# A change to a kernel

A Trainium2 kernel in Tile for eight cores. Each change is traced through the code before it is run; then its result is given, and at the end why.

## The inputs

From the reference program:

~~~python
kernel_name = 'mk_seq_postln_d1_jaxref_r8_0f6d5a'
~~~

The reference program's inputs, by name, type and shape, before any split over the cores:

~~~text
L0_attn_x: bfloat16 [2, 1024, 512]
L0_attn_Wq: bfloat16 [512, 512]
L0_attn_Wk: bfloat16 [512, 128]
L0_attn_Wv: bfloat16 [512, 128]
L0_attn_Wo: bfloat16 [512, 512]
L0_ffn_gate_w: bfloat16 [16, 512]
L0_ffn_w_gate_up: bfloat16 [16, 256, 512]
L0_ffn_w_down: bfloat16 [16, 512, 128]
L0_ffn_shared_w_gate_up: bfloat16 [1024, 512]
L0_ffn_shared_w_down: bfloat16 [512, 512]
~~~

## The kernel

This version passes the check below.

~~~python
import numpy as np
import ml_dtypes
from contextlib import ExitStack
import concourse.bass as bass
from concourse import mybir
BF = mybir.dt.bfloat16
F16 = mybir.dt.float16
F32 = mybir.dt.float32
E = mybir.EngineType
ACTF = mybir.ActivationFunctionType
ALU = mybir.AluOpType
PSUM = bass.MemoryType.PSUM
ALL = ("core_a", "core_b", "hbm")
GROUPS = [list(range(8))]
S = 1024
PE_MASK = (0,)
D = 512
EPS = 1e-5
def input_shard_spec():
    return {
        "L0_attn_x": ("core_a", None, None),
        "L0_ffn_w_gate_up": (ALL, None, None),
        "L0_ffn_w_down": (ALL, None, None),
        "L0_ffn_shared_w_gate_up": (ALL, None),
        "L0_ffn_shared_w_down": (ALL, None),
    }
def _tables():
    inv = 1.0 / 10000.0 ** (np.arange(0, 16, 2, dtype=np.float64) / 16)
    ang = np.arange(S, dtype=np.float64)[None, :] * inv[:, None]
    cos, sin = np.cos(ang), np.sin(ang)
    tab = np.zeros((32, S), np.float64)
    for d in range(16):
        tab[d] = cos[d // 2]
        tab[16 + d] = sin[d // 2] * (1.0 if d % 2 == 0 else -1.0)
    tab = np.tile(tab, (4, 1)).astype(np.float16)
    p = np.arange(128)[:, None]
    i = np.arange(32)[None, :]
    per = []
    for c in range(4):
        keep = p <= 4 * i + c
        mask = np.concatenate([np.where(keep, 0.0, -1e30), keep], 1).astype(ml_dtypes.bfloat16).view(np.float16)
        per.append(np.concatenate([tab[:, 256 * c : 256 * c + 256], tab[:, c::4], mask], 1))
    ident = np.eye(128)
    perm = np.zeros((128, 128))
    for j in range(4):
        for d in range(16):
            perm[32 * j + d, 32 * j + d] = 1
            perm[32 * j + 16 + (d ^ 1), 32 * j + d] = 1
            perm[32 * j + (d ^ 1), 32 * j + 16 + d] = 1
            perm[32 * j + 16 + d, 32 * j + 16 + d] = 1
    cst = np.concatenate([ident, perm], 1).astype(ml_dtypes.bfloat16)
    return np.ascontiguousarray(np.stack(per)), cst
def kernel(tc, ins, outs):
    nc = tc.nc
    x, Wq, Wk, Wv, Wo = (ins["L0_attn_" + n] for n in ("x", "Wq", "Wk", "Wv", "Wo"))
    gate_w, wgu, wd, sgu, sd = (
        ins["L0_ffn_" + n] for n in ("gate_w", "w_gate_up", "w_down", "shared_w_gate_up", "shared_w_down")
    )
    out = outs[0]
    per, cst = _tables()
    per_d = nc.inline_tensor(per, name="per_c")
    cst_d = nc.inline_tensor(cst, name="cst_c")
    pid = nc.partition_id()
    c = pid % 4
    ab = pid // 4
    with ExitStack() as st:
        const = st.enter_context(tc.tile_pool(name="const", bufs=1))
        att = st.enter_context(tc.tile_pool(name="att", bufs=1))
        early = st.enter_context(tc.tile_pool(name="early", bufs=1))
        first_cm = tc.tile_pool(name="first", bufs=1, reuse_waits="tile")
        first = first_cm.__enter__()
        misc = st.enter_context(tc.tile_pool(name="misc", bufs=2, space=PSUM))
        ybank = st.enter_context(tc.tile_pool(name="ybank", bufs=1, space=PSUM))
        start_cm = tc.tile_pool(name="start", bufs=5, space=PSUM, reuse_waits="tile")
        startp = start_cm.__enter__()
        st.enter_context(tc.manual_schedule(engines={E.PE, E.Pool, E.DVE, E.Activation}))
        def mt(shape, dt=F32):
            return misc.tile(shape, dt, tag="m", name="m")
        def ps_tile(shape, dt=F32):
            return startp.tile(shape, dt, tag="p", name="p")
        kg = [const.tile([128, 8, 256], F16, name=f"kg{G}") for G in range(2)]
        vg = const.tile([128, 8, 256], F16, name="vg")
        gs = const.tile([128, 8, 768], BF, name="gs")
        ge = [const.tile([128, 8, 1536], BF, name=f"ge{e}") for e in range(2)]
        every = [const.tile([128, 8, D], BF, name="ev0")] + [
            const.tile([128, 8, D // 2], BF, name=f"ev{h}") for h in (1, 2)
        ]
        shared = [kg[0], vg, kg[1], gs, *ge, *every]
        cc = st.enter_context(
            tc.collective(replica_groups=GROUPS, shared_outs=[t[:] for t in shared], sems=9)
        )
        def allgather(n, src):
            dst = shared[n]
            inc = cc.remote_dma_broadcast_einops(
                dst[:], src, remote_sem=cc.sems[n], repeat="R p f -> S p R f"
            )
            cc.wait_inc(cc.sems[n], inc, acquire=[dst[:]])
        cs = const.tile([128, 256], BF, name="cs")
        nc.scalar.dma_start(out=cs[:], in_=cst_d[:, :])
        ident, perm = cs[:, 0:128], cs[:, 128:256]
        wk = first.tile([128, 4, 128], BF, name="wk")
        nc.scalar.dma_start(out=wk[:], in_=Wk[:, :].rearrange("(k p) n -> p k n", p=128))
        xk = first.tile([128, 2, D], BF, name="xk")
        nc.sync.dma_start(
            out=xk[:], in_=x[0, :, :].rearrange("(c b p) h -> c p b h", c=4, p=128)[bass.ds(c, 1)].squeeze(0)
        )
        wv = first.tile([128, 4, 128], BF, name="wv")
        nc.sync.dma_start(out=wv[:], in_=Wv[:, :].rearrange("(k p) n -> p k n", p=128))
        pc = const.tile([128, 576], F16, name="pc")
        nc.sync.dma_start(out=pc[:], in_=per_d[:, :, :][bass.ds(c, 1)].squeeze(0))
        m01 = pc[:, 544:576].bitcast(BF)
        tk, tq, mk = pc[:, 0:256], pc[:, 256:512], pc[:, 512:544].bitcast(BF)
        wq = first.tile([128, 4, 512], BF, name="wq")
        nc.sync.dma_start(out=wq[:], in_=Wq[:, :].rearrange("(k p) n -> p k n", p=128))
        xo = const.tile([128, 2, D], BF, name="xo")
        nc.sync.dma_start(
            out=xo[:], in_=x[0, :, :].rearrange("(t p c) h -> c p t h", c=4, p=128)[bass.ds(c, 1)].squeeze(0)
        )
        sgu_n = early.tile([128, D], BF, name="sgu_n")
        nc.sync.dma_start(out=sgu_n[:], in_=sgu[:, :])
        sd_n = early.tile([64, D], BF, name="sd_n")
        nc.sync.dma_start(out=sd_n[:], in_=sd[:, :])
        zz = const.tile([128, 512], BF, name="zz")
        nc.vector.memset(zz[:], 0.0)
        pw = const.tile([128, 1], F32, name="pw")
        nc.gpsimd.memset(pw[:], -0.5)
        vaug = const.tile([128, 8, 8, 32], F16, name="vaug")
        nc.gpsimd.memset(vaug[:], 1.0)
        KT = [att.tile([128, 4, S], F16, name=f"KT{G}") for G in range(2)]
        QT = [att.tile([128, 4, 256], F16, name=f"QT{G}") for G in range(2)]
        ptz = {off: att.tile([128, 16, 128], BF, name=f"ptz{off}") for off in (32, 64, 96)}
        for G in range(2):
            nc.vector.memset(KT[G][:].rearrange("p j k -> p (j k)").bitcast(F32), 0.0)
        for off in ptz:
            nc.gpsimd.memset(ptz[off][:, :, 0:off], 0.0)
        idf = const.tile([128, 128], F32, name="idf")
        nc.vector.tensor_copy(idf[:], ident)
        ident16 = const.tile([128, 128], F16, name="ident16")
        nc.vector.tensor_copy(ident16[:], ident)
        def spin(n, alloc=ps_tile, w=256):
            ps = alloc([128, 512])
            for _ in range(n):
                nc.tensor.matmul(ps[:, 0:w], zz[:, 0:128], zz[:, 0:w], start=True, stop=True)
        spin(9, w=512)
        wkd = first.tile([128, 32, 2, 16], BF, name="wkd")
        wqd = first.tile([128, 32, 2, 16, 4], BF, name="wqd")
        wkd_v = wkd[:].rearrange("p (k G j) s d -> p k G (j s d)", k=4, G=2)
        wqd_v = wqd[:].rearrange("p (k G j) s d e -> p k G e (j s d)", k=4, G=2)
        for s_, eng in ((0, nc.vector.tensor_copy), (1, nc.scalar.copy)):
            eng(wkd[:, :, s_, :], wk[:].rearrange("p k (g d) -> p (k g) d", d=16))
        wqd_g = wqd[:].rearrange("p (k G j) s d e -> p G s k j d e", k=4, G=2)
        wq_g = wq[:].rearrange("p k (G j e d) -> p G k j d e", G=2, j=4, e=4)
        def dup_q(eng, G, s_):
            for k in range(4):
                eng(wqd_g[:, G, s_, k], wq_g[:, G, k])
        def xposes(dst, src):
            for b, eng in ((0, nc.vector.tensor_copy), (1, nc.scalar.copy)):
                ps = ps_tile([128, 4, 128], BF)
                for k in range(4):
                    nc.tensor.transpose(ps[:, k, :], src[:, b, 128 * k : 128 * k + 128], ident)
                eng(dst[:, :, 128 * b : 128 * b + 128], ps[:])
        xkT = first.tile([128, 4, 256], BF, name="xkT")
        xposes(xkT, xk)
        spin(4)
        kab = first.tile([128, 2, 256], F16, name="kab")
        for G in range(2):
            ps = ps_tile([128, 256])
            for k in range(4):
                nc.tensor.matmul(ps[:], wkd_v[:, k, G], xkT[:, k, :], start=k == 0, stop=k == 3)
            nc.vector.tensor_mul(kab[:, G], ps[:], tk)
        psv = ps_tile([128, 2, 128])
        for b in range(2):
            for k in range(4):
                nc.tensor.matmul(
                    psv[:, b, :], xkT[:, k, 128 * b : 128 * b + 128], wv[:, k, :], start=k == 0, stop=k == 3
                )
        km = [first.tile([128, 256], F16, name=f"km{G}") for G in range(2)]
        vm = first.tile([128, 256], F16, name="vm")
        for G, eng in ((0, nc.vector.tensor_copy), (1, nc.scalar.copy)):
            ps = ps_tile([128, 256])
            nc.tensor.matmul(ps[:], perm, kab[:, G], start=True, stop=True)
            if G == 1:
                nc.scalar.copy(vm[:], psv[:].rearrange("p b n -> p (b n)"))
            eng(km[G][:], ps[:])
        allgather(0, km[0][:])
        allgather(1, vm[:])
        allgather(2, km[1][:])
        dup_q(nc.vector.tensor_copy, 0, 0)
        dup_q(nc.scalar.copy, 0, 1)
        xoT = first.tile([128, 4, 256], BF, name="xoT")
        spin(8)
        xposes(xoT, xo)
        dup_q(nc.vector.tensor_copy, 1, 0)
        dup_q(nc.scalar.copy, 1, 1)
        gu_n = early.tile([128, 4, D], BF, name="gu_n")
        nc.scalar.dma_start(out=gu_n[:], in_=wgu[:, :, :].rearrange("e (b p) h -> p (e b) h", p=128))
        wd_n = early.tile([128, 8, 128], BF, name="wd_n")
        nc.scalar.dma_start(out=wd_n[:], in_=wd[:, :, :].rearrange("e (b p) i -> p (e b) i", p=128))
        gw_n = early.tile([16, D], BF, name="gw_n")
        nc.scalar.dma_start(out=gw_n[:], in_=gate_w[:, :])
        wo = const.tile([128, 4, D], BF, name="wo")
        nc.scalar.dma_start(out=wo[:], in_=Wo[:, :].rearrange("(k p) n -> p k n", p=128))
        def keys(G, eng, js):
            src = kg[G][:].rearrange("p (a r) f -> p a r f", a=2)
            for j in js:
                rows = slice(32 * j, 32 * j + 32)
                eng(
                    KT[G][rows, j, :].rearrange("p (r t) -> p r t", r=4),
                    src[rows, bass.ds(ab, 1)].squeeze(1),
                )
        def queries(G, alloc):
            for e2 in range(2):
                ps = alloc([128, 2, 256])
                for e in range(2):
                    for k in range(4):
                        nc.tensor.matmul(
                            ps[:, e, :], wqd_v[:, k, G, 2 * e2 + e], xoT[:, k, :], start=k == 0, stop=k == 3
                        )
                    if e == 0:
                        yield
                nc.vector.tensor_mul(
                    QT[G][:, 2 * e2 : 2 * e2 + 2, :], ps[:], tq.unsqueeze(1).to_broadcast([128, 2, 256])
                )
                yield
        keys(0, nc.vector.tensor_copy, (0, 1))
        keys(0, nc.gpsimd.tensor_copy, (2,))
        keys(0, nc.scalar.copy, (3,))
        for _ in queries(0, ps_tile):
            pass
        vgb = vg[:].rearrange("p (a r) f -> p a r f", a=2)[:, bass.ds(ab, 1)].squeeze(1)
        vgb = vgb.rearrange("p r (b g d) -> p (r b) g d", b=2, g=8)
        nc.vector.tensor_copy(vaug[:, :, :, 0:16], vgb)
        me = [early.tile([128, 1536], BF, name=f"me{e}") for e in range(2)]
        gT = const.tile([128, 4, 16], F32, name="gT")
        def expert_chunks():
            ms = early.tile([128, 768], BF, name="ms")
            ps = mt([128, 768], BF)
            for k in range(4):
                nc.tensor.transpose(ps[:, 128 * k : 128 * k + 128], sgu_n[:, 128 * k : 128 * k + 128], ident)
            for s in range(4):
                nc.tensor.transpose(
                    ps[:, 512 + 64 * s : 576 + 64 * s], sd_n[:, 128 * s : 128 * s + 128], ident[0:64, 0:64]
                )
            nc.vector.tensor_copy(ms[:], ps[:])
            allgather(3, ms[:])
            yield
            for e in range(2):
                ps = mt([128, 4, 2, 128], BF)
                for k in range(4):
                    for b in range(2):
                        nc.tensor.transpose(ps[:, k, b, :], gu_n[:, 2 * e + b, 128 * k : 128 * k + 128], ident)
                    if k == 1:
                        yield
                nc.vector.tensor_copy(me[e][:, 0:1024], ps[:].rearrange("p k b i -> p (k b i)"))
                yield
                ps = mt([128, 512], BF)
                for b in range(4):
                    nc.tensor.transpose(ps[:, 128 * b : 128 * b + 128], wd_n[:, 4 * e + b, :], ident)
                nc.vector.tensor_copy(me[e][:, 1024:1536], ps[:])
                allgather(4 + e, me[e][:])
                yield
            ps = mt([128, 4, 16], BF)
            for k in range(4):
                nc.tensor.transpose(ps[:, k, :], gw_n[:, 128 * k : 128 * k + 128], ident[0:16, 0:16])
            nc.vector.tensor_copy(gT[:], ps[:])
            yield
        sgu_g = gs[:, :, 0:512].rearrange("p r (k i) -> p r k i", k=4)
        sd_g = gs[:, :, 512:768].rearrange("p r (s h) -> p s r h", s=4)
        gu_g = [g[:, :, 0:1024].rearrange("p r (k i) -> p r k i", k=4) for g in ge]
        wd_g = [g[:, :, 1024:1536] for g in ge]
        start_cm.__exit__(None, None, None)
        def units(half):
            if half == 0:
                return [(half, G, kbs) for G in range(2) for kbs in ((0,), (1,), (2, 3))]
            return [(half, G, kbs) for G in range(2) for kbs in ((0,), (1,), (2,), (3,), (4,), (5,), (6, 7))]
        on = [att.tile([128, 2, 16, 16], F16, name=f"on{h}") for h in range(2)]
        class Attn:
            def __init__(self, spool, pvpool):
                self.spool, self.pvpool = spool, pvpool
                self.pts = {}
            @staticmethod
            def geom(u):
                half, G, kbs = u
                pos = 0
                for kb in kbs:
                    off = max(0, 32 * kb - 128 * half)
                    yield kb, off, 128 - off, 32 * kb >= 128 * half, pos
                    pos += 4 * (128 - off)
            def scores(self, u, jp):
                half, G, kbs = u
                sp = self.spool.tile([128, 2, 512], F32, name="sp")
                def cols(a, pos, n):
                    return sp[:, a, pos : pos + 4 * n].rearrange("p (e n) -> p e n", e=4)
                blocks = list(self.geom(u))
                for a in range(2):
                    todo = [(kb, off, n, diag, pos, m) for m in (0, 1) for kb, off, n, diag, pos in blocks if not m or (diag and half in PE_MASK)]
                    for x_, (kb, off, n, diag, pos, m) in enumerate(todo):
                        flags = dict(start=x_ == 0, stop=x_ == len(todo) - 1)
                        if m:
                            nc.tensor.matmul(
                                cols(a, pos, n)[:, :, 0:32], ident, mk.unsqueeze(1).to_broadcast([128, 4, 32]), **flags
                            )
                        else:
                            nc.tensor.matmul(
                                cols(a, pos, n),
                                KT[G][:, 2 * jp + a, 128 * kb : 128 * kb + 128],
                                QT[G][:, :, 128 * half + off : 128 * half + 128],
                                **flags,
                            )
                for kb, off, n, diag, pos in self.geom(u):
                    w = pos + 4 * n
                    if jp == 0:
                        self.pts[u, kb] = ptz[off] if off else att.tile([128, 16, 128], BF, name="pt", tag="pt", bufs=3)
                    nc.scalar.activation(
                        self.pts[u, kb][:, 8 * jp : 8 * jp + 8, off:128].rearrange("p (a e) n -> p a e n", a=2),
                        sp[:, :, pos:w].rearrange("p a (e n) -> p a e n", e=4),
                        ACTF.Exp,
                        scale=0.25,
                    )
            def values(self, u):
                half, G, kbs = u
                if kbs[0] == 0:
                    self.pv = self.pvpool.tile([128, 16, 32], F32, name="pv")
                last = kbs[-1] == (3 if half == 0 else 7)
                for kb, off, n, diag, pos in self.geom(u):
                    pt = self.pts[u, kb]
                    if diag and half not in PE_MASK:
                        d = pt[:, :, off : off + 32]
                        nc.vector.tensor_mul(d, d, m01.unsqueeze(1).to_broadcast([128, 16, 32]))
                    for j in range(4):
                        for e in range(4):
                            nc.tensor.matmul(
                                self.pv[:, 4 * j + e, 0:17],
                                pt[:, 4 * j + e, :],
                                vaug[:, kb, 4 * G + j, 0:17],
                                start=kb == 0 and j == 0 and e == 0,
                                stop=last and kb == kbs[-1] and j == 3 and e == 3,
                            )
                if last:
                    rs = att.tile([128, 16], F32, name="rs", bufs=2)
                    nc.vector.reciprocal(rs[:], self.pv[:, :, 16])
                    nc.vector.tensor_mul(
                        on[half][:, G], self.pv[:, :, 0:16], rs[:].unsqueeze(2).to_broadcast([128, 16, 16])
                    )
        def layernorm(dst, src, lo=0, hi=None):
            stt = work.tile([128, 6], F32, name="stt")
            nc.vector.bn_stats(stt[:], src)
            mv = work.tile([128, 2], F32, name="mv")
            nc.vector.bn_aggr(mv[:], stt[:])
            rstd = work.tile([128, 1], F32, name="rstd")
            nc.gpsimd.tensor_scalar_add(rstd[:], mv[:, 1:2], EPS)
            nc.gpsimd.tensor_tensor(rstd[:], rstd[:], pw[:], ALU.pow)
            def apply():
                for d, s in zip(dst, [src] if len(dst) == 1 else [src[:, 0:256], src[:, 256:512]]):
                    nc.vector.tensor_scalar(d, s, mv[:, 0:1], rstd[:], ALU.subtract, ALU.mult)
            return apply
        class Post:
            def __init__(self, half, alloc):
                self.half, self.alloc = half, alloc
            def flip(self):
                of = on[self.half][:].rearrange("p G h d -> p (G h d)")
                ps = self.alloc([128, 4, 128], F16)
                idh = ident16[:]
                for k in range(4):
                    nc.tensor.transpose(ps[:, k, :], of[:, 128 * k : 128 * k + 128], idh)
                oT = work.tile([128, 4, 128], F16, name="oT")
                (nc.scalar.copy if self.half else nc.vector.tensor_copy)(oT[:], ps[:])
                self.oT = oT
            def proj(self):
                ps = self.alloc([128, 512], F32)
                for k in range(4):
                    nc.tensor.matmul(ps[:], self.oT[:, k, :], wo[:, k, :], start=k == 0, stop=k == 3)
                r = work.tile([128, 512], F32, name="r", tag="r")
                nc.vector.tensor_add(r[:], ps[:], xo[:, self.half, :])
                self.x1 = work.tile([128, 512], F32, name="x1")
                self.ln = layernorm([self.x1[:]], r[:])
            def xT(self):
                ps = self.alloc([128, 4, 128], F32)
                for k in range(4):
                    nc.tensor.transpose(ps[:, k, :], self.x1[:, 128 * k : 128 * k + 128], idf[:])
                self.x1T = work.tile([128, 4, 128], F16, name="x1T")
                x1Tf = self.x1Tf = work.tile([128, 4, 128], F32, name="x1Tf", bufs=1)
                if self.half:
                    nc.scalar.copy(self.x1T[:], ps[:])
                    nc.vector.tensor_copy(x1Tf[:], ps[:])
                else:
                    nc.vector.tensor_copy(x1Tf[:], ps[:])
                    nc.vector.tensor_copy(self.x1T[:], x1Tf[:])
            def route(self):
                lg = self.alloc([128, 16], F32)
                for k in range(4):
                    nc.tensor.matmul(lg[:], self.x1Tf[:, k, :], gT[:, k, :], start=k == 0, stop=k == 3)
                l = work.tile([128, 16], F32, name="l")
                nc.vector.tensor_copy(l[:], lg[:])
                m8 = work.tile([128, 8], F32, name="m8")
                nc.vector.max(m8[:], l[:])
                nm = work.tile([128, 1], F32, name="nm")
                nc.vector.tensor_scalar_mul(nm[:], m8[:, 0:1], -1.0)
                p = work.tile([128, 16], F32, name="p")
                nc.scalar.activation(p[:], l[:], ACTF.Exp, bias=nm[:])
                self.rt = l, m8, p
            def route2(self):
                l, m8, p = self.rt
                pm = work.tile([128, 16], F32, name="pm")
                den = work.tile([128, 1], F32, name="den")
                nc.vector.scalar_tensor_tensor(
                    pm[:], l[:], m8[:, 1:2], p[:], ALU.is_ge, ALU.mult, accum_out=den[:]
                )
                rd = work.tile([128, 1], F32, name="rd")
                nc.vector.reciprocal(rd[:], den[:])
                self.cb = work.tile([128, 16], BF, name="cb")
                nc.vector.tensor_scalar(self.cb[:], pm[:], rd[:], 0.5, ALU.mult, ALU.mult)
            def cT(self):
                ps = self.alloc([16, 128], BF)
                nc.tensor.transpose(ps[:], self.cb[:], ident)
                self.cbT = work.tile([16, 128], BF, name="cbT")
                nc.vector.tensor_copy(self.cbT[:], ps[:])
                self.cw = work.tile([128, 2, 8, 128], BF, name="cw")
            def cwb(self, q):
                ps = self.alloc([128, 4, 128], F32)
                for i in range(4):
                    e = 2 * (4 * (q % 2) + i) + q // 2
                    nc.tensor.matmul(ps[:, i, :], ident[0:16, e : e + 1].to_broadcast([16, 128]), self.cbT[:], start=True, stop=True)
                (nc.scalar.copy if self.half else nc.vector.tensor_copy)(self.cw[:, q // 2, 4 * (q % 2) : 4 * (q % 2) + 4, :], ps[:])
        class Ffn:
            def __init__(self, post, gpool, ypool):
                self.post, self.gpool, self.ypool = post, gpool, ypool
                self.gu = []
                self.deep = False
            def gate_up(self, batch, which, q):
                if q == 0:
                    self.gu = self.gu[:which] + [self.gpool()]
                dst = self.gu[which]
                for k in range(4):
                    if batch == 0:
                        lw = sgu_g[:, 4 * which + q, k, :]
                    else:
                        lw = gu_g[(batch - 1) // 2][:, 4 * ((batch - 1) % 2) + q, k, 128 * which : 128 * which + 128]
                    nc.tensor.matmul(
                        dst[:, 128 * q : 128 * q + 128], lw, self.post.x1T[:, k, :], start=k == 0, stop=k == 3
                    )
                if which == 1 and q == 1:
                    self.s2 = work.tile([128, 512], BF, name="s2")
                    nc.vector.scalar_tensor_tensor(self.s2[:], self.th[:], 1.0, self.gu[0], ALU.add, ALU.mult)
                    if batch:
                        b = batch - 1
                        cwv = self.post.cw[:, b // 2, 4 * (b % 2) : 4 * (b % 2) + 4, :]
                        s3 = work.tile([128, 512], BF, name="s3")
                        nc.vector.tensor_mul(s3[:], self.s2[:], cwv.rearrange("p e t -> p (e t)"))
                        self.s2 = s3
                if q < 3:
                    return
                if which == 0:
                    th = work.tile([128, 512], BF, name="th")
                    nc.scalar.activation(th[:], dst, ACTF.Tanh, scale=0.5)
                    self.th = th
                    return
                a = work.tile([128, 4, 128], BF, name="a")
                af = a[:].rearrange("p e t -> p (e t)")
                if batch == 0:
                    nc.vector.scalar_tensor_tensor(af, self.s2[:], 0.5, dst, ALU.mult, ALU.mult)
                else:
                    for h in (0, 1) if batch == 4 and self.post.half else (slice(0, 512),):
                        h = slice(256 * h, 256 * h + 256) if isinstance(h, int) else h
                        nc.vector.tensor_mul(af[:, h], self.s2[:, h], dst[:, h])
                self.a = a
            def down(self, batch, q, a):
                if batch == 0:
                    if q == 0:
                        self.y = self.ypool()
                    rhs = sd_g[:, q]
                else:
                    b = batch - 1
                    rhs = wd_g[b // 2][:, 4 * (b % 2) + q, :]
                nc.tensor.matmul(
                    self.y, a[:, q, :], rhs, start=batch == 0 and q == 0, stop=batch == 4 and q == 3
                )
            def chunks(self):
                prev = None
                for batch in range(6):
                    g = [("g", batch, 0, q) for q in range(4)] if batch < 5 else []
                    u = [("g", batch, 1, q) for q in range(4)] if batch < 5 else []
                    pa = prev
                    dn = [("d", batch - 1, q, pa) for q in range(4)] if pa is not None else []
                    ch = g + u + dn if self.deep else g + dn + u
                    for i, t in enumerate(ch):
                        if t[0] == "g":
                            self.gate_up(*t[1:])
                        else:
                            self.down(*t[1:])
                        yield
                    prev = self.a
            def finish(self, pieces):
                r2 = work.tile([128, 512], F32, name="r2", tag="r")
                nc.vector.tensor_add(r2[:], self.y, self.post.x1[:])
                fin = work.tile([128, 512], BF, name="fin")
                w = 512 // len(pieces)
                parts = [fin[:, w * i : w * i + w] for i in range(len(pieces))]
                layernorm(parts, r2[:])()
                half = self.post.half
                for i, (n, part) in enumerate(zip(pieces, parts)):
                    allgather(n, part)
                for i, n in enumerate(pieces):
                    for b in range(2):
                        nc.sync.dma_start(
                            out=out[b, 512 * half : 512 * half + 512, w * i : w * i + w].rearrange(
                                "(p c) h -> p c h", c=4
                            ),
                            in_=shared[n][:, 4 * b : 4 * b + 4, :],
                        )
        def take(gen, n):
            for _ in range(n):
                if next(gen, "end") == "end":
                    return False
            return True
        def yalloc(shape, dt=F32):
            return ybank.tile(shape, dt, tag="y", name="y")
        post = [Post(0, mt), Post(1, None)]
        def ytile():
            return ybank.tile([128, 512], F32, tag="y", name="y")[:]
        fA = Ffn(post[0], lambda: mt([128, 512])[:], ytile)
        pa = post[0]
        def ffn_a():
            pa.alloc = yalloc
            fA.deep = True
            yield from fA.chunks()
        seq = units(0) + units(1)
        n_a = len(units(0))
        ex = expert_chunks()
        fill = ffn_a()
        with tc.tile_pool(name="spool", bufs=2, space=PSUM, reuse_waits="tile") as spool, tc.tile_pool(
            name="pvpool", bufs=1, space=PSUM, reuse_waits="tile"
        ) as pvpool:
            at = Attn(spool, pvpool)
            at.scores(seq[0], 0)
            at.scores(seq[0], 1)
            q1 = queries(1, mt)
            take(q1, 2)
            at.scores(seq[1], 0)
            keys(1, nc.gpsimd.tensor_copy, range(4))
            side = [pa.route, pa.route2, pa.cT] + [lambda q=q: pa.cwb(q) for q in range(4)]
            for i, u in enumerate(seq):
                if i + 1 < len(seq):
                    at.scores(seq[i + 1], 1)
                at.values(u)
                if i + 2 < len(seq):
                    at.scores(seq[i + 2], 0)
                if i == 0:
                    take(q1, 3)
                    first_cm.__exit__(None, None, None)
                    work = st.enter_context(tc.tile_pool(name="work", bufs=2, reuse_waits="tile"))
                elif i <= 5:
                    take(ex, (1, 2, 1, 0, 1)[i - 1])
                elif i == 6:
                    take(ex, 1)
                    pa.flip()
                elif i == 7:
                    take(ex, 1)
                    pa.proj()
                elif i == 8:
                    take(ex, 2)
                elif i == 9:
                    pa.ln()
                    pa.xT()
                else:
                    if i > 10 and side:
                        side.pop(0)()
                    take(fill, 2)
        with tc.tile_pool(name="xpool", bufs=5, space=PSUM, reuse_waits="tile") as xpool:
            def xt(shape, dt=F32):
                return xpool.tile(shape, dt, tag="x", name="x")
            p = post[1]
            p.alloc = xt
            fA.gpool, fA.deep = (lambda: xt([128, 512])[:]), True
            fB = Ffn(p, fA.gpool, ytile)
            fB.deep = True
            gB = fB.chunks()
            def rest():
                while take(fill, 1):
                    yield
                for _ in range(8):
                    take(gB, 1)
                    yield
            r = rest()
            for f, n in (
                (p.flip, 3),
                (p.proj, 9),
                (lambda: p.ln(), 4),
                (p.xT, 5),
                (p.route, 6),
                (p.route2, 4),
                (p.cT, 3),
                (lambda: p.cwb(0), 2),
                (lambda: p.cwb(1), 2),
                (lambda: p.cwb(2), 2),
                (lambda: p.cwb(3), 0),
            ):
                f()
                take(r, n)
            while take(r, 1):
                pass
            fA.finish([6])
            for _ in gB:
                pass
            fB.finish([7, 8])
~~~

## The check

Each version is built for the chip and then run in the instruction-level simulator with its race detector on. The run must end, and the outputs must be finite and agree with the reference within bounds. A version can fail by a data race, a semaphore race, a deadlock, NaN or inf, wrong values, a read of memory that it has not written, or a refusal by the build. The simulator fills memory that was never written with NaN and refuses most reads of bytes that still belong to an earlier tile. Tile gives a tile its slot at its first write; tiles of one tag take their slots in the order in which the code first writes them, while other ready work may be reordered; a deadlock over slots is found when the kernel is built. The race detector takes semaphore waits and drains, with what follows from them, as order. Queue order serves between TensorE's matmuls and transposes, except in the row-tile case below; on another engine it does not order a compute instruction's write after an earlier compute instruction's read, whatever the distance. It also counts as data races, when nothing orders them, two engines on one PSUM bank and 32-partition quadrant, reads included; two matmuls from different row tiles of one tiling mode into one bank and quadrant; and two Pool instructions in which different Q7 cores both read or both write the same 16 partitions, the cores being counted from each operand's start partition. A wait on an engine's compute instruction covers its earlier compute instructions. Most reads of SBUF or PSUM bytes last written under another tensor's name are refused, padding included.

## Change 1, to the kernel above

~~~diff
--- before.py
+++ after.py
@@ -3,6 +3,7 @@
 from contextlib import ExitStack
 import concourse.bass as bass
 from concourse import mybir
+AX = mybir.AxisListType.X
 BF = mybir.dt.bfloat16
 F16 = mybir.dt.float16
 F32 = mybir.dt.float32
@@ -13,9 +14,11 @@
 ALL = ("core_a", "core_b", "hbm")
 GROUPS = [list(range(8))]
 S = 1024
-PE_MASK = (0,)
 D = 512
 EPS = 1e-5
+QK_SCALE = 0.125
+EXP_SCALE = 0.25 / QK_SCALE**2
+MAX_SCORE = 80.0
 def input_shard_spec():
     return {
         "L0_attn_x": ("core_a", None, None),
@@ -32,13 +35,12 @@
     for d in range(16):
         tab[d] = cos[d // 2]
         tab[16 + d] = sin[d // 2] * (1.0 if d % 2 == 0 else -1.0)
-    tab = np.tile(tab, (4, 1)).astype(np.float16)
+    tab = (np.tile(tab, (4, 1)) * QK_SCALE).astype(np.float16)
     p = np.arange(128)[:, None]
     i = np.arange(32)[None, :]
     per = []
     for c in range(4):
-        keep = p <= 4 * i + c
-        mask = np.concatenate([np.where(keep, 0.0, -1e30), keep], 1).astype(ml_dtypes.bfloat16).view(np.float16)
+        mask = np.where(p <= 4 * i + c, 0.0, -1e30).astype(ml_dtypes.bfloat16).view(np.float16)
         per.append(np.concatenate([tab[:, 256 * c : 256 * c + 256], tab[:, c::4], mask], 1))
     ident = np.eye(128)
     perm = np.zeros((128, 128))
@@ -48,7 +50,8 @@
             perm[32 * j + 16 + (d ^ 1), 32 * j + d] = 1
             perm[32 * j + (d ^ 1), 32 * j + 16 + d] = 1
             perm[32 * j + 16 + d, 32 * j + 16 + d] = 1
-    cst = np.concatenate([ident, perm], 1).astype(ml_dtypes.bfloat16)
+    groups = np.repeat(np.eye(4), 32, 0)
+    cst = np.concatenate([ident, perm, groups], 1).astype(ml_dtypes.bfloat16)
     return np.ascontiguousarray(np.stack(per)), cst
 def kernel(tc, ins, outs):
     nc = tc.nc
@@ -95,9 +98,9 @@
                 dst[:], src, remote_sem=cc.sems[n], repeat="R p f -> S p R f"
             )
             cc.wait_inc(cc.sems[n], inc, acquire=[dst[:]])
-        cs = const.tile([128, 256], BF, name="cs")
+        cs = const.tile([128, 260], BF, name="cs")
         nc.scalar.dma_start(out=cs[:], in_=cst_d[:, :])
-        ident, perm = cs[:, 0:128], cs[:, 128:256]
+        ident, perm, groups = cs[:, 0:128], cs[:, 128:256], cs[:, 256:260]
         wk = first.tile([128, 4, 128], BF, name="wk")
         nc.scalar.dma_start(out=wk[:], in_=Wk[:, :].rearrange("(k p) n -> p k n", p=128))
         xk = first.tile([128, 2, D], BF, name="xk")
@@ -106,9 +109,8 @@
         )
         wv = first.tile([128, 4, 128], BF, name="wv")
         nc.sync.dma_start(out=wv[:], in_=Wv[:, :].rearrange("(k p) n -> p k n", p=128))
-        pc = const.tile([128, 576], F16, name="pc")
+        pc = const.tile([128, 544], F16, name="pc")
         nc.sync.dma_start(out=pc[:], in_=per_d[:, :, :][bass.ds(c, 1)].squeeze(0))
-        m01 = pc[:, 544:576].bitcast(BF)
         tk, tq, mk = pc[:, 0:256], pc[:, 256:512], pc[:, 512:544].bitcast(BF)
         wq = first.tile([128, 4, 512], BF, name="wq")
         nc.sync.dma_start(out=wq[:], in_=Wq[:, :].rearrange("(k p) n -> p k n", p=128))
@@ -293,7 +295,7 @@
                     return sp[:, a, pos : pos + 4 * n].rearrange("p (e n) -> p e n", e=4)
                 blocks = list(self.geom(u))
                 for a in range(2):
-                    todo = [(kb, off, n, diag, pos, m) for m in (0, 1) for kb, off, n, diag, pos in blocks if not m or (diag and half in PE_MASK)]
+                    todo = [(kb, off, n, diag, pos, m) for m in (0, 1) for kb, off, n, diag, pos in blocks if diag or not m]
                     for x_, (kb, off, n, diag, pos, m) in enumerate(todo):
                         flags = dict(start=x_ == 0, stop=x_ == len(todo) - 1)
                         if m:
@@ -315,7 +317,7 @@
                         self.pts[u, kb][:, 8 * jp : 8 * jp + 8, off:128].rearrange("p (a e) n -> p a e n", a=2),
                         sp[:, :, pos:w].rearrange("p a (e n) -> p a e n", e=4),
                         ACTF.Exp,
-                        scale=0.25,
+                        scale=EXP_SCALE,
                     )
             def values(self, u):
                 half, G, kbs = u
@@ -324,9 +326,6 @@
                 last = kbs[-1] == (3 if half == 0 else 7)
                 for kb, off, n, diag, pos in self.geom(u):
                     pt = self.pts[u, kb]
-                    if diag and half not in PE_MASK:
-                        d = pt[:, :, off : off + 32]
-                        nc.vector.tensor_mul(d, d, m01.unsqueeze(1).to_broadcast([128, 16, 32]))
                     for j in range(4):
                         for e in range(4):
                             nc.tensor.matmul(
@@ -528,6 +527,90 @@
         n_a = len(units(0))
         ex = expert_chunks()
         fill = ffn_a()
+        sq = [att.tile([128, 2, S], BF, name=f"sq{G}") for G in range(2)]
+        flag = att.tile([1, 1], mybir.dt.int32, name="flag")
+        mwide = att.tile([128, 224], BF, name="mwide")
+        def squares(G):
+            q = QT[G][:].rearrange("p e q -> p (e q)")
+            nc.vector.tensor_mul(sq[G][:, 0], q, q)
+            k = kg[G][:].rearrange("p (a r) f -> p a r f", a=2)[:, bass.ds(ab, 1)].squeeze(1)
+            nc.vector.tensor_mul(sq[G][:, 1].rearrange("p (r t) -> p r t", r=4), k, k)
+        def norms():
+            ps = mt([128, 2, 16, 4])
+            for i in range(32):
+                X, G, ch = i // 16, i // 8 % 2, i % 8
+                nc.tensor.matmul(
+                    ps[:, X, i % 16, :], sq[G][:, X, 128 * ch : 128 * ch + 128], groups, start=i == 0, stop=i == 31
+                )
+            mx = att.tile([128, 2], F32, name="mx")
+            nc.vector.reduce_max(mx[:], ps[:].rearrange("p x c j -> p x (c j)"), axis=AX)
+            return mx
+        def bound(mx):
+            ps = mt([1, 2, 128])
+            for X in range(2):
+                nc.tensor.matmul(ps[:, X, :], mx[:, X : X + 1], idf[:], start=X == 0, stop=X == 1)
+            m2 = att.tile([1, 2], F32, name="m2")
+            nc.vector.reduce_max(m2[:], ps[:], axis=AX)
+            pr = att.tile([1, 1], F32, name="pr")
+            nc.vector.tensor_mul(pr[:], m2[:, 0:1], m2[:, 1:2])
+            nc.vector.tensor_single_scalar(flag[:], pr[:], (MAX_SCORE / EXP_SCALE) ** 2, ALU.is_le)
+        def exact_attention(half, alloc):
+            nc.vector.memset(mwide[:, 0:96], -1e30)
+            nc.vector.tensor_copy(mwide[:, 96:128], mk)
+            nc.vector.memset(mwide[:, 128:224], 0.0)
+            nkb = 4 if half == 0 else 8
+            for G in range(2):
+                for h in range(16):
+                    segs = []
+                    mx = att.tile([128, 2], F32, name="xm", bufs=2)
+                    for g in range(nkb // 4):
+                        ps = alloc([128, 512])
+                        segs.append(ps)
+                        diag = [kb for kb in range(4 * g, 4 * g + 4) if 32 * kb >= 128 * half]
+                        nc.tensor.matmul(
+                            ps[:],
+                            QT[G][:, h % 4, 128 * half : 128 * half + 128],
+                            KT[G][:, h // 4, 512 * g : 512 * g + 512],
+                            start=True,
+                            stop=not diag,
+                        )
+                        for kb in diag:
+                            off = 32 * kb - 128 * half
+                            nc.tensor.matmul(
+                                ps[:, 128 * (kb % 4) : 128 * (kb % 4) + 128],
+                                mwide[:, 96 - off : 224 - off],
+                                ident,
+                                start=False,
+                                stop=kb == diag[-1],
+                            )
+                        nc.vector.reduce_max(mx[:, g : g + 1], ps[:], axis=AX)
+                    if nkb == 8:
+                        nc.vector.tensor_max(mx[:, 0:1], mx[:, 0:1], mx[:, 1:2])
+                    nm = att.tile([128, 1], F32, name="xn", bufs=2)
+                    nc.vector.tensor_scalar_mul(nm[:], mx[:, 0:1], -EXP_SCALE)
+                    pt = att.tile([128, 16, 128], BF, name="pt", tag="pt", bufs=3)
+                    pn = pt[:, 0:8].rearrange("p k q -> p (k q)")
+                    for g, ps in enumerate(segs):
+                        nc.scalar.activation(
+                            pn[:, 512 * g : 512 * g + 512], ps[:], ACTF.Exp, scale=EXP_SCALE, bias=nm[:]
+                        )
+                    for g in range(nkb // 4):
+                        ps = alloc([128, 4, 128], BF)
+                        for b in range(4):
+                            nc.tensor.transpose(ps[:, b, :], pt[:, 4 * g + b, :], ident)
+                        nc.vector.tensor_copy(pt[:, 8 + 4 * g : 12 + 4 * g, :], ps[:])
+                    ps = alloc([128, 32])
+                    for kb in range(nkb):
+                        nc.tensor.matmul(
+                            ps[:, 0:17],
+                            pt[:, 8 + kb, :],
+                            vaug[:, kb, 4 * G + h // 4, 0:17],
+                            start=kb == 0,
+                            stop=kb == nkb - 1,
+                        )
+                    rs = att.tile([128, 1], F32, name="xr", bufs=2)
+                    nc.vector.reciprocal(rs[:], ps[:, 16:17])
+                    nc.vector.tensor_scalar_mul(on[half][:, G, h, :], ps[:, 0:16], rs[:])
         with tc.tile_pool(name="spool", bufs=2, space=PSUM, reuse_waits="tile") as spool, tc.tile_pool(
             name="pvpool", bufs=1, space=PSUM, reuse_waits="tile"
         ) as pvpool:
@@ -549,10 +632,21 @@
                     take(q1, 3)
                     first_cm.__exit__(None, None, None)
                     work = st.enter_context(tc.tile_pool(name="work", bufs=2, reuse_waits="tile"))
+                    squares(0)
                 elif i <= 5:
                     take(ex, (1, 2, 1, 0, 1)[i - 1])
+                    if i == 1:
+                        squares(1)
+                    elif i == 3:
+                        mx = norms()
+                    elif i == 4:
+                        bound(mx)
+                    elif i == 5:
+                        safe = nc.values_load(flag[:], engines=[E.PE, E.Activation, E.DVE], min_val=0, max_val=1)
                 elif i == 6:
                     take(ex, 1)
+                    with tc.If(safe == 0):
+                        exact_attention(0, mt)
                     pa.flip()
                 elif i == 7:
                     take(ex, 1)
@@ -575,6 +669,8 @@
             fB = Ffn(p, fA.gpool, ytile)
             fB.deep = True
             gB = fB.chunks()
+            with tc.If(safe == 0):
+                exact_attention(1, xt)
             def rest():
                 while take(fill, 1):
                     yield
~~~

### Trace

1. The diff in order.
   - Top: `AX` is added, `PE_MASK` is dropped, and `QK_SCALE = 0.125`, `EXP_SCALE = 16` and `MAX_SCORE = 80` are added.
   - Tables: cos/sin are scaled by 0.125, the mask loses its 0/1 half, and `groups` [128,4] joins `cst`.
   - Tiles: `cs` becomes 260 wide, `pc` 544, and `m01` goes.
   - `scores`: every diagonal block gets the PE mask, and exp takes `EXP_SCALE`.
   - `values`: the DVE mask multiply goes.
   - New: `sq`, `flag`, `mwide` in `att`, and four functions `squares`, `norms`, `bound`, `exact_attention`.
   - Loop: calls at i = 0, 1, 3, 4, 5, 6, with a `tc.If` at i = 6 and another after `xpool` opens.

2. Scale. `tk` and `tq` each carry 0.125, so a product carries 1/64. `EXP_SCALE = 0.25 / QK_SCALE**2` = 16, and 16/64 = 0.25. The exponent is unchanged; a masked score becomes about -1.6e31, still finite in fp32, and its exp is 0.

3. Masks for half 1. Could a mask matmul land on cleared bits and overwrite? `todo` lists all m=0 blocks before m=1. For kbs (6,7): kb 6 has off 64, n 64, columns 0:256; kb 7 has off 96, n 32, columns 256:384. The first has start; the second finds clear bits and overwrites; both masks then add on set bits. For kb 4, off is 0 and n 128: the mask adds at columns 0:32 of each e. This agrees with the Trainium skill's PSUM page, where a matmul without `first_mm` adds where the bit is set. No reader of `m01` remains, and columns 512:544 of `pc` still hold the mask.

4. `squares`. G=0 runs at i=0, after `take(q1, 3)`. `queries` has four yields: two were taken before, so the three asked for include the end, and `QT[1]` is complete. `kg[G]` is acquired by `cc.wait_inc(... acquire=[dst[:]])`, and DVE already indexes `kg[0]` with `bass.ds(ab, 1)`. Shapes are 4×256 = 1024 for both halves of `sq`. Each multiply takes one tile twice, so the start quadrants agree.

5. `norms` at i=3. Index i runs 0..31. At i=0 X,G,ch = 0,0,0; at i=17 they are 1,0,1 with column 1; at i=31 they are 1,1,7 with column 15. Every 4-column group is written once, so the single start suffices. Output is 512 bytes, one bank. `reduce_max` over 64 entries gives `mx` [128,2] complete.

6. `bound` at i=4. Out is [1,128] from an fp32 lhsT [128,1] and `idf`. X=0 has start, X=1 overwrites disjoint columns with clear bits. `m2`, `pr` and `flag` are on partition 0. The test is |q|²|k|² ≤ (80/16)² = 25, so 16·|q·k| ≤ 80 by Cauchy-Schwarz. `flag` is written as 0 or 1 into int32. `values_load` at i=5 follows, on exactly the engines that `exact_attention` uses: PE, Activation, DVE. Tile orders the load after the DVE write by `flag`'s access history.

7. Open `mt` tiles. `misc` has two slots. `expert_chunks` keeps a tile open across the yield at k == 1. Yields consumed: 1 after i=1, 3 after i=2, 4 after i=3, 4 after i=4, 5 after i=5, 6 after i=6. The fifth is the mid-tile yield, so one tile is open at i=5, where no new `mt` tile is made. At i=6 `take(ex, 1)` closes it with the copy before the If. At i=3 and i=4 none is open. Inside the If a head of half 0 has score, transpose and value tiles in turn; the value tile needs the score tile's slot, whose last reader is the exp already issued. No cycle.

8. Slots of `pt` in the first If. Three slots; seq[6..10] use `pt` for kb 0..4. At i=6 seq[7] and seq[8] are live: `scores(seq[8], 0)` ran, and their `values` come later. Does head 1 then wait on seq[7], which is behind it? Only under strict rotation. Tile allocates from a free pool: seq[6]'s slot is free after `at.values(u)`, head 0 takes it and releases it after its value matmuls, and head 1 takes it again. The heads are serialized but progress.

9. Fallback values. `mwide[:, 96 - off : 224 - off]` with off 96 is 0:128, with off 0 is 96:224. Transposed by `ident`, row q < off gets -1e30, the next 32 get `mk`, later ones 0. That is the causal rule. `mx[:, 1]` is read only when `nkb == 8`, when both g wrote it. `pn` fills pt blocks 0..3 or 0..7; transposes go to blocks 8..11 or 8..15; values read `8 + kb` within those. All 32 heads rewrite `on[half]` before its `flip`. The bf16 transpose has unit step and even runs, so each element lands at its own place.

10. Second If. `xpool` has five slots; a half-1 head uses 2 + 2 + 1 tiles. `fA.gu` tiles so far come from `misc` and `y` from `ybank`, so they take no `x` slot. PSUM banks: 2 + 1 + 5 = 8. If the branch is skipped, `p.flip` must still wait for the earlier `spool`/`pvpool` readers; Tile makes those waits, and how it merges an untaken branch is not printed.

11. SBUF, in bytes with 32-byte padding.
   - `const`: shared tiles 90112, others 13952, total 104064.
   - `att`: KT 16384, QT 4096, ptz 12288, pt 12288, on 2048, rs 128, plus sq 8192 and mwide 448, plus flag, mx, m2, pr, xm, xn, xr at 320: 56192.
   - `early`: 16896.
   - `first`: 25088. `work` replaces it: r 4096, x1 4096, oT 2048, x1T 2048, x1Tf 2048, cw 8192, s2/s3/th/a 8192, fin 2048, cbT 512, small 896: 34176.
   - The later total is 211328. The limit is about 208 KiB, so about 1,500 are left. Tight, but it fits unless the builder reserves more than that, which is not printed.

12. Legality of the rest. Each new VectorE instruction has at most one tensor input in PSUM. `reduce_max` writes fp32, and no GpSimd instruction is added. `bias=nm[:]` is [128,1]. `mwide`, `xm`, `xn` and `xr` are all written inside the same If before their reads. The new PE work uses all 128 rows, so no new row tile shares a bank.

13. Weighing. No certain fault was met. The riskiest new access is the `pt` write by the If at i=6 with two units' tiles live; it closes by seq[6]'s slot being freed after `at.values(u)` and by free-pool allocation. What remains is the margin of about 1,500 bytes and the handling of tiles inside `tc.If` under the manual schedule, where a slot deadlock would be the likeliest failure. The forecast is a pass.

Verdict before the run: it passes the check (chance of passing: 66 in 100).

### Result

The version deadlocked.

~~~text
concourse.bass_interp.DeadlockException: Deadlock detected!
Tile pt_745 (needed by I-731, BassTileConditionalBlock from kernel.py::648) is waiting for a slot of tag 'pt' (without tag= or offset=, a tile's tag is its name) of pool 'att' (bufs=3); only 2 of that tag's slots are held (by pt_681, pt_724), but this control-flow block can't start until as many are free as its body uses.
If the tiles on a line above must be live at the same time, raise bufs= for their tag or give some of them another tag.
Core 0, ins I-1568, InstMatmult from kernel.py::364 deadlocked waiting for instruction I-812, InstTensorScalarPtr from kernel.py::613 to complete in instruction I-1568
Core 0, ins I-1568, InstMatmult from kernel.py::364 deadlocked waiting for instruction I-838, InstTensorScalarPtr from kernel.py::613 to complete in instruction I-1568
Core 0, ins I-1568, InstMatmult from kernel.py::364 deadlocked waiting for instruction I-731, BassTileConditionalBlock from kernel.py::648 to start in instruction I-1568
Core 0, ins I-1568, InstMatmult from kernels/tile_own_aa2af
~~~

## Trying a fix

Line 648 is `with tc.If(safe == 0):` at i == 6; the block wants `pt` slots while `pt_681` and `pt_724` hold two of three. `values(seq[6])` has freed its slot, but kb 1 and kb 2 of half 1 (seq[7], seq[8]) are scored and read only at i = 7 and 8, behind the block. This block starts only when as many `pt` slots are free as its body uses, so step 8's head-by-head progress does not apply; the 32 tiles at `tag="pt"` in `exact_attention` set it off. I-1568, the transpose in `flip` (line 364), waits for line 613's writes of `on`. The list is cut after that. The body needs storage outside this tag. A new 4096-byte slot exceeds step 11's spare bytes, about 1,500; `sq[0]` and `sq[1]`, 4096 bytes each, are last read by `norms` at i = 3.

~~~diff
--- before.py
+++ after.py
@@ -589,5 +589,5 @@
                     nm = att.tile([128, 1], F32, name="xn", bufs=2)
                     nc.vector.tensor_scalar_mul(nm[:], mx[:, 0:1], -EXP_SCALE)
-                    pt = att.tile([128, 16, 128], BF, name="pt", tag="pt", bufs=3)
+                    pt = sq[h % 2][:].rearrange("p x (b q) -> p (x b) q", q=128)
                     pn = pt[:, 0:8].rearrange("p k q -> p (k q)")
                     for g, ps in enumerate(segs):
~~~

The body no longer asks for a `pt` slot, so seq[7] and seq[8] may stay live across it. Each `sq` tile holds 2 × 1024 = 16 × 128 bf16 elements; heads alternate between the two and Tile orders reuse by accesses. SBUF does not grow. No `m` tile is open at i = 6 and no `x` tile at the second block. Left over are the margin of about 1,500 bytes and `mwide`, first written inside a block and shared by both. Chance of passing: 76 in 100.

The patched version passed the check.

The pass confirms that the block can start once its body asks for no `pt` slot; it was not run on a chip, and does not show whether either If was taken. The patch cures the fault and keeps the change, with two buffers for the fallback heads instead of three. "are scored" is too wide: seq[8] has only `jp` 0 scored before the block. The second If calls the same function and so uses `sq` too; every `values` call stands before it, so no `pt` tile was live across it and it did not have this fault.

## Why change 1 failed

The deciding rule is the message's own: a control-flow block "can't start until as many are free as its body uses". Tile schedules an If as one discrete unit, so slots are not granted to it head by head, and here a `pt` tile first written before the block counts as held when its last reader comes after the block. How many slots this body asks for is not printed; one free was too few, and 32 heads cycling through three slots likely ask for three. That the holders' readers stand behind the block is read from the loop.

Before the change there was no If. `pt` tiles were taken only by `scores` and given back by `values`, unit by unit, so three slots were enough for the units in flight.

On a chip. The build stops while the instructions are being ordered, so no program exists and nothing reaches a chip.

The trace in hindsight. Step 8 went wrong. It counted seq[7] and seq[8] as live and one slot as free, then closed with "head 0 takes it and releases it after its value matmuls, and head 1 takes it again". That assumed slots granted tile by tile inside the If.

Step 13 named a slot deadlock under `tc.If` as the likeliest failure, yet rested the pass on the same closure. Step 7 likewise argued `misc` head by head. Its yield count is right, and the patched version keeps those `mt` tiles, so that place is no fault. The byte totals of step 11 recount correctly.

To carry over. When a conditional block allocates tiles from a tag used outside it, compare the slots its whole body uses with those free at entry. Where the manual schedule keeps the readers behind the block, count as held every tile of that tag that is first written before the block, not used in it, and last read after it.
